# First block's L0 pooling computed straight from the transposed weights into four PSUM banks, with the spread, token-count and start-up schedules rearranged to suit

A Trainium2 kernel in raw Bass, reviewed for correctness before it was run.

## The reference

~~~python
import numpy as np
import jax
import jax.numpy as jnp
def _softmax(x, axis=-1):
    return jax.nn.softmax(x, axis=axis)
def _gelu(x):
    return jax.nn.gelu(x, approximate=True)
def _silu(x):
    return jax.nn.silu(x)
def _sigmoid(x):
    return jax.nn.sigmoid(x)
def _layernorm(x, axis=-1, eps=1e-05):
    m = jnp.mean(x, axis=axis, keepdims=True)
    v = jnp.var(x, axis=axis, keepdims=True)
    return (x - m) / jnp.sqrt(v + eps)
def _scatter_add(tgt, idx, src, axis=0):
    return tgt.at[idx].add(src)
def _segment_sum(src, seg, n):
    return jax.ops.segment_sum(src, seg, n)
kernel_name = 'mk_cond_resid_d4_seqx_r8_7f607d'
def setup_inputs(seed: int=0):
    np.random.seed(seed)
    _w = jnp.asarray
    def _rec_inputs():
        import jax
        import jax.numpy as jnp
        _rk = jax.random.key(seed)
        x = -0.0003929 + 0.9999 * jax.random.normal(jax.random.fold_in(_rk, 1), (128, 32, 128), jnp.float32)
        _lenS = 32 - jax.random.randint(jax.random.fold_in(_rk, 7), (128,), 0, max(1, 32 // 4) + 1, jnp.int32)
        _lenS2 = 32 - jax.random.randint(jax.random.fold_in(_rk, 8), (128,), 0, max(1, 32 // 4) + 1, jnp.int32)
        itok_B_0_2 = jax.random.randint(jax.random.fold_in(_rk, 11), (128,), 0, 3, jnp.int32)
        itok_Sx32_0_1023 = jax.random.randint(jax.random.fold_in(_rk, 13), (32, 32), 0, 128, jnp.int32)
        condB_uprev = -0.456674 + 0.753242 * jax.random.normal(jax.random.fold_in(_rk, 15), (128,), jnp.float32)
        itok_B_0_7 = jax.random.randint(jax.random.fold_in(_rk, 16), (128,), 0, 8, jnp.int32)
        itok_B_0_15 = jax.random.randint(jax.random.fold_in(_rk, 17), (128,), 0, 16, jnp.int32)
        _validS = jnp.arange(32)[None, :] < _lenS[:, None]
        _validS2 = jnp.arange(32)[None, :] < _lenS2[:, None]
        _causal = jnp.tril(jnp.ones((32, 32), dtype=bool))
        mask_SxS_bk0 = jnp.logical_not(jnp.broadcast_to(_validS[0:1, :], (32, 32)))
        mask_Sx32_bk1 = jnp.ones((32, 32), dtype=bool)
        return (x, itok_B_0_2, itok_Sx32_0_1023, condB_uprev, itok_B_0_7, itok_B_0_15, mask_SxS_bk0, mask_Sx32_bk1)
    x, itok_B_0_2, itok_Sx32_0_1023, condB_uprev, itok_B_0_7, itok_B_0_15, mask_SxS_bk0, mask_Sx32_bk1 = _rec_inputs()
    def _L0_cond_setup():
        import jax, jax.numpy as jnp
        import numpy as np
        NEG_INF = -1e+30
        key = jax.random.key(seed)
        k1, k2, k3, k4, k5 = jax.random.split(key, 5)
        B, S, D, A = (16, 128, 128, 32)
        hidden = jax.random.normal(k1, (B, S, D), dtype=jnp.float32)
        W1 = jax.random.normal(k2, (D, A), dtype=jnp.float32) / np.sqrt(D)
        b1 = jax.random.normal(k3, (A,), dtype=jnp.float32) * 0.01
        v = jax.random.normal(k4, (A,), dtype=jnp.float32) / np.sqrt(A)
        prompt_type_ids = jax.random.randint(k5, (B,), 0, 3, dtype=jnp.int32)
        return {'hidden': hidden, 'W1': W1, 'b1': b1, 'v': v, 'prompt_type_ids': prompt_type_ids}
    _L0_cond_all = _L0_cond_setup()
    _L0_cond_in = {k: v for k, v in _L0_cond_all.items() if k in ('W1', 'b1', 'v')}
    del _L0_cond_all
    def _L1_cond_setup():
        import jax, jax.numpy as jnp
        import numpy as np
        B, S, D, H = (4, 128, 128, 16)
        DH = D // H
        K_SPARSE = 32
        LAMBDA_MAX, ALPHA = (10.0, 5.0)
        SPARSE_THRESHOLD = 1.0
        key = jax.random.key(seed)
        ks = jax.random.split(key, 12)
        x = jax.random.normal(ks[0], (B, S, D), dtype=jnp.float32)
        prior_mask = jax.random.bernoulli(ks[1], 0.1, (S, S))
        prior_indices = jax.random.randint(ks[2], (S, K_SPARSE), 0, S)
        prior_index_mask = jax.random.bernoulli(ks[3], 0.9, (S, K_SPARSE))
        prior_index_mask = prior_index_mask.at[:, 0].set(True)
        u_prev = jax.random.normal(ks[4], (B, 1), dtype=jnp.float32)
        sc = 1.0 / np.sqrt(D)
        Wq = jax.random.normal(ks[5], (D, D), dtype=jnp.float32) * sc
        Wk = jax.random.normal(ks[6], (D, D), dtype=jnp.float32) * sc
        Wv = jax.random.normal(ks[7], (D, D), dtype=jnp.float32) * sc
        Wo = jax.random.normal(ks[8], (D, D), dtype=jnp.float32) * sc
        bq = jnp.zeros((D,), jnp.float32)
        bk = jnp.zeros((D,), jnp.float32)
        bv = jnp.zeros((D,), jnp.float32)
        bo = jnp.zeros((D,), jnp.float32)
        return {'x': x, 'prior_mask': prior_mask, 'prior_indices': prior_indices, 'prior_index_mask': prior_index_mask, 'u_prev': u_prev, 'Wq': Wq, 'bq': bq, 'Wk': Wk, 'bk': bk, 'Wv': Wv, 'bv': bv, 'Wo': Wo, 'bo': bo}
    _L1_cond_all = _L1_cond_setup()
    _L1_cond_in = {k: v for k, v in _L1_cond_all.items() if k in ('Wq', 'bq', 'Wk', 'bk', 'Wv', 'bv', 'Wo', 'bo')}
    del _L1_cond_all
    def _L2_cond_setup():
        import jax, jax.numpy as jnp
        import numpy as np
        B, S, D, F = (32, 64, 128, 512)
        R_COMMON, R_DOMAIN, E = (16, 16, 8)
        ALPHA = 2.0
        def _expert_lora(x, expert_ids, Wa, Wb):
            Ab = Wa[expert_ids]
            Bb = Wb[expert_ids]
            low = jnp.einsum('bsd,brd->bsr', x, Ab)
            return ALPHA * jnp.einsum('bsr,bor->bso', low, Bb)
        key = jax.random.key(seed)
        ks = jax.random.split(key, 12)
        sd = lambda k, shape: jax.random.normal(k, shape, dtype=jnp.float32) * (1.0 / np.sqrt(shape[-1]))
        return {'hidden_states': jax.random.normal(ks[0], (B, S, D), dtype=jnp.float32), 'expert_ids': jax.random.randint(ks[1], (B,), 0, E, dtype=jnp.int32), 'wi': sd(ks[2], (F, D)), 'wo': sd(ks[3], (D, F)), 'common_wi_a': sd(ks[4], (R_COMMON, D)), 'common_wi_b': sd(ks[5], (F, R_COMMON)), 'common_wo_a': sd(ks[6], (R_COMMON, F)), 'common_wo_b': sd(ks[7], (D, R_COMMON)), 'experts_wi_a': sd(ks[8], (E, R_DOMAIN, D)), 'experts_wi_b': sd(ks[9], (F, R_DOMAIN)) * jnp.ones((E, 1, 1)) * 0.0 + sd(ks[9], (E, F, R_DOMAIN)), 'experts_wo_a': sd(ks[10], (E, R_DOMAIN, F)), 'experts_wo_b': sd(ks[11], (E, D, R_DOMAIN))}
    _L2_cond_all = _L2_cond_setup()
    _L2_cond_in = {k: v for k, v in _L2_cond_all.items() if k in ('wi', 'wo', 'common_wi_a', 'common_wi_b', 'common_wo_a', 'common_wo_b', 'experts_wi_a', 'experts_wi_b', 'experts_wo_a', 'experts_wo_b')}
    del _L2_cond_all
    def _L3_cond_setup():
        import jax, jax.numpy as jnp
        import numpy as np
        B, N, DIM = (32, 128, 128)
        HID = 512
        PART = 32
        OUT = 128
        SHARED = OUT - PART
        E = 16
        key = jax.random.key(seed)
        ks = jax.random.split(key, 8)
        s = 0.02
        return {'x': jax.random.normal(ks[0], (B, N, DIM), dtype=jnp.float32), 'indices': jax.random.randint(ks[1], (B,), 0, E, dtype=jnp.int64), 'fc1_w': jax.random.normal(ks[2], (HID, DIM), dtype=jnp.float32) * s, 'fc1_b': jnp.zeros((HID,), dtype=jnp.float32), 'fc2_w': jax.random.normal(ks[3], (SHARED, HID), dtype=jnp.float32) * s, 'fc2_b': jnp.zeros((SHARED,), dtype=jnp.float32), 'experts_w': jax.random.normal(ks[4], (E, PART, HID), dtype=jnp.float32) * s, 'experts_b': jnp.zeros((E, PART), dtype=jnp.float32)}
    _L3_cond_all = _L3_cond_setup()
    _L3_cond_in = {k: v for k, v in _L3_cond_all.items() if k in ('fc1_w', 'fc1_b', 'fc2_w', 'fc2_b', 'experts_w', 'experts_b')}
    del _L3_cond_all
    return {'x': x, 'itok_B_0_2': itok_B_0_2, 'itok_Sx32_0_1023': itok_Sx32_0_1023, 'condB_uprev': condB_uprev, 'itok_B_0_7': itok_B_0_7, 'itok_B_0_15': itok_B_0_15, 'mask_SxS_bk0': mask_SxS_bk0, 'mask_Sx32_bk1': mask_Sx32_bk1, 'L0_cond_W1': _L0_cond_in['W1'], 'L0_cond_b1': _L0_cond_in['b1'], 'L0_cond_v': _L0_cond_in['v'], 'L1_cond_Wq': _L1_cond_in['Wq'], 'L1_cond_bq': _L1_cond_in['bq'], 'L1_cond_Wk': _L1_cond_in['Wk'], 'L1_cond_bk': _L1_cond_in['bk'], 'L1_cond_Wv': _L1_cond_in['Wv'], 'L1_cond_bv': _L1_cond_in['bv'], 'L1_cond_Wo': _L1_cond_in['Wo'], 'L1_cond_bo': _L1_cond_in['bo'], 'L2_cond_wi': _L2_cond_in['wi'], 'L2_cond_wo': _L2_cond_in['wo'], 'L2_cond_common_wi_a': _L2_cond_in['common_wi_a'], 'L2_cond_common_wi_b': _L2_cond_in['common_wi_b'], 'L2_cond_common_wo_a': _L2_cond_in['common_wo_a'], 'L2_cond_common_wo_b': _L2_cond_in['common_wo_b'], 'L2_cond_experts_wi_a': _L2_cond_in['experts_wi_a'], 'L2_cond_experts_wi_b': _L2_cond_in['experts_wi_b'], 'L2_cond_experts_wo_a': _L2_cond_in['experts_wo_a'], 'L2_cond_experts_wo_b': _L2_cond_in['experts_wo_b'], 'L3_cond_fc1_w': _L3_cond_in['fc1_w'], 'L3_cond_fc1_b': _L3_cond_in['fc1_b'], 'L3_cond_fc2_w': _L3_cond_in['fc2_w'], 'L3_cond_fc2_b': _L3_cond_in['fc2_b'], 'L3_cond_experts_w': _L3_cond_in['experts_w'], 'L3_cond_experts_b': _L3_cond_in['experts_b']}
def reference(x, itok_B_0_2, itok_Sx32_0_1023, condB_uprev, itok_B_0_7, itok_B_0_15, mask_SxS_bk0, mask_Sx32_bk1, L0_cond_W1, L0_cond_b1, L0_cond_v, L1_cond_Wq, L1_cond_bq, L1_cond_Wk, L1_cond_bk, L1_cond_Wv, L1_cond_bv, L1_cond_Wo, L1_cond_bo, L2_cond_wi, L2_cond_wo, L2_cond_common_wi_a, L2_cond_common_wi_b, L2_cond_common_wo_a, L2_cond_common_wo_b, L2_cond_experts_wi_a, L2_cond_experts_wi_b, L2_cond_experts_wo_a, L2_cond_experts_wo_b, L3_cond_fc1_w, L3_cond_fc1_b, L3_cond_fc2_w, L3_cond_fc2_b, L3_cond_experts_w, L3_cond_experts_b):
    import jax
    import jax.numpy as jnp
    def _L0_cond_ref(hidden, W1, b1, v, prompt_type_ids):
        import jax, jax.numpy as jnp
        import numpy as np
        NEG_INF = -1e+30
        B, S, D = hidden.shape
        attn_in = jnp.tanh(jnp.einsum('bsd,da->bsa', hidden, W1) + b1)
        scores = jnp.einsum('bsa,a->bs', attn_in, v)
        idx = jnp.arange(S)
        j = idx[:, None]
        l = idx[None, :]
        prefix_m = l <= j
        postfix_m = l >= j
        cloze_m = l != j
        pt = prompt_type_ids[:, None, None]
        mask = jnp.where(pt == 0, prefix_m[None], jnp.where(pt == 1, postfix_m[None], cloze_m[None]))
        masked_scores = jnp.where(mask, scores[:, None, :], NEG_INF)
        p = jax.nn.softmax(masked_scores, axis=-1)
        cnt = jnp.sum(mask, axis=-1).astype(hidden.dtype)
        pooled = jnp.einsum('bjl,bld->bjd', p, hidden) / cnt[..., None]
        return pooled
    def _L1_cond_ref(x, prior_mask, prior_indices, prior_index_mask, u_prev, Wq, bq, Wk, bk, Wv, bv, Wo, bo):
        import jax, jax.numpy as jnp
        import numpy as np
        B, S, D, H = (4, 128, 128, 16)
        DH = D // H
        K_SPARSE = 32
        LAMBDA_MAX, ALPHA = (10.0, 5.0)
        SPARSE_THRESHOLD = 1.0
        Bb, Ss, Dd = x.shape
        scale = 1.0 / jnp.sqrt(jnp.asarray(DH, x.dtype))
        def proj(W, b):
            return (x @ W.T + b).reshape(Bb, Ss, H, DH).transpose(0, 2, 1, 3)
        Q, K, V = (proj(Wq, bq), proj(Wk, bk), proj(Wv, bv))
        lam = LAMBDA_MAX * jnp.exp(-ALPHA * u_prev.reshape(Bb))
        use_sparse = lam >= SPARSE_THRESHOLD
        scores = jnp.einsum('bhqd,bhkd->bhqk', Q, K) * scale
        prior_bias = jnp.where(prior_mask[:Ss, :Ss], 0.0, -1.0).astype(x.dtype)
        bias = lam[:, None, None, None] * prior_bias[None, None]
        dense_out = jnp.einsum('bhqk,bhkd->bhqd', jax.nn.softmax(scores + bias, axis=-1), V)
        idx = prior_indices[:Ss]
        Kg = K[:, :, idx]
        Vg = V[:, :, idx]
        s_scores = jnp.einsum('bhsd,bhskd->bhsk', Q, Kg) * scale
        s_scores = jnp.where(prior_index_mask[:Ss][None, None], s_scores, jnp.asarray(-jnp.inf, x.dtype))
        sparse_out = jnp.einsum('bhsk,bhskd->bhsd', jax.nn.softmax(s_scores, axis=-1), Vg)
        out = jnp.where(use_sparse[:, None, None, None], sparse_out, dense_out)
        out = out.transpose(0, 2, 1, 3).reshape(Bb, Ss, Dd)
        return out @ Wo.T + bo
    def _L2_cond_ref(hidden_states, expert_ids, wi, wo, common_wi_a, common_wi_b, common_wo_a, common_wo_b, experts_wi_a, experts_wi_b, experts_wo_a, experts_wo_b):
        import jax, jax.numpy as jnp
        import numpy as np
        B, S, D, F = (32, 64, 128, 512)
        R_COMMON, R_DOMAIN, E = (16, 16, 8)
        ALPHA = 2.0
        def _expert_lora(x, expert_ids, Wa, Wb):
            Ab = Wa[expert_ids]
            Bb = Wb[expert_ids]
            low = jnp.einsum('bsd,brd->bsr', x, Ab)
            return ALPHA * jnp.einsum('bsr,bor->bso', low, Bb)
        x = hidden_states
        hidden_i = jnp.einsum('bsd,fd->bsf', x, wi)
        hidden_i += ALPHA * jnp.einsum('bsr,fr->bsf', jnp.einsum('bsd,rd->bsr', x, common_wi_a), common_wi_b)
        hidden_i += _expert_lora(x, expert_ids, experts_wi_a, experts_wi_b)
        hidden_i = jax.nn.relu(hidden_i)
        hidden_o = jnp.einsum('bsf,df->bsd', hidden_i, wo)
        hidden_o += ALPHA * jnp.einsum('bsr,dr->bsd', jnp.einsum('bsf,rf->bsr', hidden_i, common_wo_a), common_wo_b)
        hidden_o += _expert_lora(hidden_i, expert_ids, experts_wo_a, experts_wo_b)
        return hidden_o
    def _L3_cond_ref(x, indices, fc1_w, fc1_b, fc2_w, fc2_b, experts_w, experts_b):
        import jax, jax.numpy as jnp
        import numpy as np
        B, N, DIM = (32, 128, 128)
        HID = 512
        PART = 32
        OUT = 128
        SHARED = OUT - PART
        E = 16
        h = jax.nn.gelu(jnp.einsum('bnd,hd->bnh', x, fc1_w) + fc1_b, approximate=False)
        shared = jnp.einsum('bnh,sh->bns', h, fc2_w) + fc2_b
        We = experts_w[indices]
        be = experts_b[indices]
        expert_x = jnp.einsum('bnh,bph->bnp', h, We) + be[:, None, :]
        return jnp.concatenate([shared, expert_x], axis=-1)
    x = x + _L0_cond_ref(x, L0_cond_W1, L0_cond_b1, L0_cond_v, itok_B_0_2)
    x = x + _L1_cond_ref(x, mask_SxS_bk0, itok_Sx32_0_1023, mask_Sx32_bk1, condB_uprev[:, None], L1_cond_Wq, L1_cond_bq, L1_cond_Wk, L1_cond_bk, L1_cond_Wv, L1_cond_bv, L1_cond_Wo, L1_cond_bo)
    x = x + _L2_cond_ref(x, itok_B_0_7, L2_cond_wi, L2_cond_wo, L2_cond_common_wi_a, L2_cond_common_wi_b, L2_cond_common_wo_a, L2_cond_common_wo_b, L2_cond_experts_wi_a, L2_cond_experts_wi_b, L2_cond_experts_wo_a, L2_cond_experts_wo_b)
    x = x + _L3_cond_ref(x, itok_B_0_15, L3_cond_fc1_w, L3_cond_fc1_b, L3_cond_fc2_w, L3_cond_fc2_b, L3_cond_experts_w, L3_cond_experts_b)
    return x
_drawn_inputs = setup_inputs
def setup_inputs(seed=0):
    import zlib
    import numpy as np
    out = dict(_drawn_inputs(seed))
    spreads = {'L1_cond_bq': (0.0, 0.1),
     'L1_cond_bk': (0.0, 2.0),
     'L1_cond_bv': (0.0, 0.1),
     'L1_cond_bo': (0.0, 0.1),
     'L3_cond_fc1_b': (0.0, 2.0),
     'L3_cond_fc2_b': (0.0, 0.8),
     'L3_cond_experts_b': (0.0, 0.8)}
    factors = {'L0_cond_b1': 64.0}
    for name, (base, spread) in spreads.items():
        noise = np.random.default_rng([zlib.crc32(name.encode()), seed]).standard_normal(out[name].shape)
        drawn = base * np.exp(spread * noise) if base else spread * noise
        out[name] = jnp.asarray(drawn.astype(out[name].dtype))
    for name, factor in factors.items():
        out[name] = (out[name] * factor).astype(out[name].dtype)
    return out
~~~

## The kernel before

This version passed the check below.

Parts that the change does not touch are left out, as marked.

~~~python
from contextlib import ExitStack
import concourse.bass as bass
from concourse import mybir
F32 = mybir.dt.float32
F32R = mybir.dt.float32r
I32 = mybir.dt.int32
U8 = mybir.dt.uint8
ALU = mybir.AluOpType
ACT = mybir.ActivationFunctionType
AX = mybir.AxisListType
P = 128
B = 128
S = 32
D = 128
Q4 = P // S
G = 4
TOK = G * P
NBLK = B * S // TOK
ROWS = G * Q4
TILES = B // Q4
A0 = 32
TH = 3
H = 16
DH = D // H
HG = 4
H4 = H // HG
F = 512
FC = F // P
RANK = 16
E2 = 8
E3 = 16
PART = 32
SHARED = D - PART
SCALE = DH ** -0.5
NEG = -1e30
LAM_MAX, LAM_RATE, ALPHA = 10.0, 5.0, 2.0
# ... lines 37 to 40 left out
R_IA, R_IB, R_OA, R_OB, R_FB, R_END = 0, D, D + F, D + 2 * F, 2 * D + 2 * F, 3 * D + 2 * F
# ... lines 42 to 44 left out
EARLY = W_END + R_END + I_END
DMA_ROWS = [r for r in range(ROWS) if r % Q4 != Q4 - 1]
def cond_resid_kernel(nc, xt, xn, ints, bools, cols, attn_w, rank_w, ffn_w, fc2t, e3t, out):
    with ExitStack() as ctx:
        def sb(name, shape, dt=F32):
            return ctx.enter_context(nc.sbuf_tensor(name, shape, dt))
        def bank(name):
            return ctx.enter_context(nc.psum_tensor(name, [P, 512], F32))
        def sem(name):
            return ctx.enter_context(nc.semaphore(name))
# ... lines 55 to 77 left out
        neg_c = sb("neg_c", [P, TILES])
        masked = sb("masked", [P, TILES, S])
        cnt = sb("cnt", [P, TILES])
        idxm = sb("idxm", [P, S])
        mk = sb("mk", [P, 2 * S])
# ... lines 83 to 85 left out
        ntab = sb("ntab", [P, S])
        lam = sb("lam", [P, TILES])
        sparse = sb("sparse", [P, TILES])
        dense = sb("dense", [P, TILES])
        bias = sb("bias", [P, TILES, S])
        hits = bias
        oh2 = sb("oh2", [P, B])
# ... lines 93 to 97 left out
        under = sb("under", [P, B])
        xT, xN = sb("xT", [D, TOK]), sb("xN", [P, G, D])
        th = sb("th", [P, P])
        l0s = sb("l0s", [P, G, S])
# ... lines 102 to 104 left out
        poolP = sb("poolP", [P, G, P])
        poolT = sb("poolT", [P, G, S])
        x1T = sb("x1T", [D, TOK])
        bqk = sb("bqk", [P, 2])
        qT = sb("qT", [P, TOK])
        kb = sb("kb", [P, H4, TOK])
        vb = sb("vb", [P, G, H, Q4, DH + 1])
        sc = sb("sc", [P, 2, H, S])
        rmax = sb("rmax", [P, 2, H])
        ex = sb("ex", [P, 2, H, S])
        pt = sb("pt", [P, 2, H, S])
        rc = sb("rc", [P, 2, G, Q4])
        on = sb("on", [P, G, Q4, HG, DH])
        oT = sb("oT", [P, G, P])
        x2T = sb("x2T", [D, TOK])
        x2p = parts("x2", [D, TOK])
        lowm = sb("lowm", [P, TOK])
        lowp = parts("lowp", [P, TOK])
        outn = lowm[:, :].rearrange("p (g d) -> p g d", g=G)
        x3T = sb("x3T", [D, TOK])
        x3p = parts("x3", [D, TOK])
        x3bn = sb("x3bn", [P, 2, TOK])
        x3b, x3n = (x3bn[:, k, :] for k in range(2))
        btmp = x3bn[:, :, :].rearrange("p k (t s) -> p (k t) s", s=S)
        hT = sb("hT", [P, FC, TOK])
        hid = sb("hid", [P, FC, TOK])
        rw = sb("rw", [P, ROWS, FC, D])
        o_s = sb("o_s", [P, G, D])
        pA0, pA1, pS0, pS1, pV, pB0, pB1, pB2 = (
            bank(n) for n in ("pA0", "pA1", "pS0", "pS1", "pV", "pB0", "pB1", "pB2"))
        pS = [pS0, pS1]
        GIN = [pB1, pB2, pS0, pS1]
        WOUT = [[pB1, pA0, pB0, pB2], [pB1, pS0, pB0, pB2]]
        ld_cols, ld_ints, ld_bools, ld_scorer, ld_w1 = (
            sem("ld_cols"), sem("ld_ints"), sem("ld_bools"), sem("ld_scorer"), sem("ld_w1"))
        ld_attn, ld_rank, ld_ffn, ld_rw = sem("ld_attn"), sem("ld_rank"), sem("ld_ffn"), sem("ld_rw")
        ld_xT, ld_xN, st_out = sem("ld_xT"), sem("ld_xN"), sem("st_out")
        prep = sem("prep")
        w_high, w_low = sem("w_high"), sem("w_low")
        prep_act, prep_pe, prep_pool = sem("prep_act"), sem("prep_pe"), sem("prep_pool")
        ids_sb = sem("ids_sb")
        tables, vblk_sb, busy_sb = sem("tables"), sem("vblk_sb"), sem("busy_sb")
        h_ps, th_sb, s_ps = sem("h_ps"), sem("th_sb"), sem("s_ps")
        l0_step, l0_exp, spread_sb, pool_ps, x1_sb = (
            sem("l0_step"), sem("l0_exp"), sem("spread_sb"), sem("pool_ps"), sem("x1_sb"))
        q_ps, k_ps, v_ps = sem("q_ps"), sem("k_ps"), sem("v_ps")
        bqk_sb, q_sb, k_sb, v_sb = sem("bqk_sb"), sem("q_sb"), sem("k_sb"), sem("v_sb")
        sc_begun, sc_ps, sc_sb, mx_sb = sem("sc_begun"), sem("sc_ps"), sem("sc_sb"), sem("mx_sb")
        sub_sb, ex_sb, pt_sb, pv_ps = sem("sub_sb"), sem("ex_sb"), sem("pt_sb"), sem("pv_ps")
        rc_sb, on_sb, o_sb = sem("rc_sb"), sem("on_sb"), sem("o_sb")
        wo_ps, x2_sb, x2h_sb, x2l_sb = sem("wo_ps"), sem("x2_sb"), sem("x2h_sb"), sem("x2l_sb")
# ... lines 156 to 169 left out
        N_FFN, N_RW = 2, 1 + FC
        PREP_VEC = [0]
        def bias_steps(first, last):
# ... lines 173 to 178 left out
            return ((b, by_token(ltab), by_tile(sparse), ALU.mult),
                    (t, by_token(ntab), by_tile(dense), ALU.mult), (b, b, t, ALU.add))
        block = ctx.enter_context(nc.Block())
        @block.sync
        def _(sp):
            def load_xT(i):
                at(sp, x1_sb, i)
                sp.dma_start(xT[:, :], xt[i]).then_inc(ld_xT, 16)
            def load_xN(i):
                at(sp, pool_ps, i)
                sp.dma_start(xN[:, :, :], xn[i]).then_inc(ld_xN, 16)
            def load_x(i):
                load_xT(i)
# ... lines 192 to 234 left out
        def _(pool):
# ... lines 236 to 299 left out
            def biased_x3(i):
                at(pool, x3l_sb, i + 1)
                at(pool, x3t_ps, i)
                pool.tensor_tensor(x3b[:, :].rearrange("p (r s) -> p r s", s=S),
                                   x3T[:, :].rearrange("p (r s) -> p r s", s=S),
                                   fbias[:, bass.ds(ROWS * i, ROWS)].unsqueeze(2).to_broadcast([P, ROWS, S]),
                                   ALU.add).then_inc(x3b_sb, 1)
            def expert_weights(i, part):
                if isinstance(i, int) and i == NBLK - 1:
# ... lines 309 to 327 left out
            halves = cols_s[:, C_HEAD:C_HEAD + H4].rearrange("p (k o) -> p k o", k=2)
            pool.tensor_tensor(emask[:, :], halves[:, :, 0], halves[:, :, 1], ALU.add).then_inc(bpair_sb, 1)
            pool.wait_ge(bpair_sb, 1)
            pool.tensor_tensor(emask[:, :], emask[:, :], emask[:, :], ALU.add).then_inc(bpair_sb, 1)
            subtract_max(0, 0)
            subtract_max(0, 1)
# ... lines 334 to 368 left out
        def _(act):
# ... lines 370 to 372 left out
            act.wait_ge(ld_cols, 16)
            act.activation(lam[:, :], cols_s[:, C_U:C_U + TILES], ACT.Exp, scale=-LAM_RATE).then_inc(prep_act, 1)
            def tanh(i):
                at(act, h_ps, i + 1)
                act.activation(th[:, :], pV[:, 0:P], ACT.Tanh, bias=scorer_s[:, 0:1]).then_inc(th_sb, 1)
            def l0_exps(i):
                at(act, l0_step, L0_STEPS * i + 3)
                act.activation(l0e[:, :, :], l0s[:, :, :], ACT.Exp).then_inc(l0_exp, 1)
            def spread_weights(i):
                at(act, l0_step, L0_STEPS * (i + 1))
                at(act, pool_ps, i)
                for q in range(Q4):
                    k = slice(S * q, S * q + S)
                    act.activation(poolP[k, :, k], poolT[k, :, :], ACT.Copy).then_inc(spread_sb, 1)
            def queries(i):
                at(act, q_ps, i + 1)
                at(act, sc_ps, HG * i)
                act.activation(qT[:, :], pA1[:, :], ACT.Identity, bias=bqk[:, 0:1]).then_inc(q_sb, 1)
            def values(i):
                at(act, v_ps, i + 1)
                for q in range(Q4):
                    part = slice(S * q, S * q + S)
                    act.activation(vb[part, :, :, q, 0:DH].rearrange("p g h d -> p (g h) d"),
                                   pV[part, :].rearrange("p (n d) -> p n d", d=DH), ACT.Copy).then_inc(v_sb, 1)
            def exps(i, g):
                t = G * i + g
# ... lines 399 to 401 left out
            def relu(i, c):
                at(act, hid_ps, FC * i + c + 1)
                act.activation(hid[:, c, :], [pB1, pB2, pB0, pB1][c][:, :], ACT.Relu).then_inc(hid_sb, 1)
            def gelu(i, c):
                at(act, g_ps, FC * i + c + 1)
                act.activation(hT[:, c, :], GIN[c][:, :], ACT.Gelu,
                               bias=cols_s[:, C_FC1B + c:C_FC1B + c + 1]).then_inc(g_sb, 1)
            def out_rows(i):
                at(act, out_ps, G * (i + 1))
                act.activation(outn[:, :, :].rearrange("p g d -> p (g d)"), pB2[:, :], ACT.Copy).then_inc(outn_sb, 1)
            def out_factor():
                act.wait_ge(aT_ps, 1)
                act.activation(aT[:, :], pA1[:, :], ACT.Copy).then_inc(aT_sb, 1)
            def expert_out(half, j):
                act.wait_ge(weff_ps, Q4 * half + j + 1)
# ... lines 417 to 419 left out
            def x2_high(i):
                at(act, x2_sb, i + 1)
                act.activation(x2p[0][:, :], x2T[:, :], ACT.Copy).then_inc(x2h_sb, 1)
            def table(n, function):
                at(act, tables, 2 * n - (2 if function is ACT.Exp else 1))
                act.activation(spare[:, :], cols_s[:, C_IOTA:C_IOTA + 1], function).then_inc(tables, 1)
            def weight_highs(to, first, width):
                act.activation(ffn_p[0][:, to:to + width], ffn_s[:, first:first + width], ACT.Copy).then_inc(w_high, 1)
            def token_major(i, ps=pB0):
                at(act, x3t_ps, i + 1)
                act.activation(x3n[:, :], ps[:, :], ACT.Copy).then_inc(x3n_sb, 1)
            def next_x():
                act.wait_ge(x1_sb, 1)
                act.dma_start(xT[:, :], xt[1]).then_inc(ld_xT, 16)
                act.wait_ge(pool_ps, 1)
                act.dma_start(xN[:, :, :], xn[1]).then_inc(ld_xN, 16)
            for hg in range(HG):
                k = slice(S * hg, S * hg + S)
                act.activation(bqk[k, :], cols_s[k, C_BQ:C_BK + HG].rearrange("p (b a) -> p a b", b=2)[:, hg, :],
                               ACT.Copy).then_inc(bqk_sb, 1)
            act.wait_ge(ld_scorer, 32)
            tanh(0)
            l0_exps(0)
            act.wait_ge(busy_sb, 2)
            spread_weights(0)
            act.wait_ge(prep, P_COUNT)
            act.activation(ltab[:, :], ctab[:, :], ACT.Ln).then_inc(prep_act, 1)
            next_x()
            act.wait_ge(bqk_sb, HG)
            queries(0)
            act.activation(spare[:, :], cols_s[:, C_IOTA:C_IOTA + 1], ACT.Exp).then_inc(prep_act, 1)
            act.wait_ge(prep_act, 3)
            act.wait_ge(prep_pool, 1 + Q4)
            values(0)
            act.wait_ge(ld_ffn, 16 * N_FFN)
            weight_highs(N_EIA, W_EIA, P + F)
            exps(0, 0)
            weight_highs(N_FC1, W_FC1, F)
            exps(0, 1)
            out_factor()
            tanh(1)
            exps(0, 2)
            l0_exps(1)
            expert_out(0, 0)
            expert_out(0, 1)
            exps(0, 3)
            expert_out(0, 2)
            expert_out(0, 3)
            spread_weights(1)
            act.wait_ge(prep, P_PRODUCTS)
            weight_highs(N_I, W_I, F)
# ... lines 471 to 474 left out
            x2_high(0)
            def step_of(n, last, next_block=True):
                queries(n)
                table(n, ACT.Exp)
# ... lines 479 to 494 left out
                if next_block:
                    spread_weights(n + 1)
                out_rows(n - 1)
                x2_high(n)
# ... lines 499 to 506 left out
            out_rows(NBLK - 1)
            token_major(NBLK - 2, pA1)
            for c in range(FC):
                gelu(NBLK - 1, c)
            act.wait_ge(res_sb, NBLK - 1)
            token_major(NBLK - 1)
        @block.tensor
        def _(pe):
            mm = pe.matmul
            def keep_busy(n, ps, w):
                for _ in range(n):
                    mm(ps[:, :], w[:, 0:P], w[:, 0:TOK], start=True, stop=True)
            def scorer_in(i):
                at(pe, ld_xT, 16 * (i + 1))
                at(pe, x2_sb, i - 1)
                rows = xT[:, :].rearrange("p (g q s) -> p g q s", g=G, q=Q4)
                for q in range(Q4):
                    last = mm(pV[S * q:S * q + S, 0:P], w1_s[:, 0:A0], rows[:, :, q, :], start=True, stop=True)
                last.then_inc(h_ps, 1)
            def scorer_out(i):
                at(pe, th_sb, i + 1)
                at(pe, q_sb, i)
                mm(pA1[:, 0:P], vblk[:, :], th[:, :], start=True, stop=True).then_inc(s_ps, 1)
            def pooling(i):
                at(pe, ld_xN, 16 * (i + 1))
                at(pe, spread_sb, Q4 * (i + 1))
                at(pe, k_sb, i)
                for g in range(G):
                    last = mm(pA0[:, P * g:P * g + P], xN[:, g, :], poolP[:, g, :], start=True, stop=True)
                last.then_inc(pool_ps, 1)
            def project(i, ps, w, done):
                at(pe, x1_sb, i + 1)
                mm(ps[:, :], w[:, :], x1T[:, :], start=True, stop=True).then_inc(done, 1)
            def queries(i):
                project(i, pA1, wq_s, q_ps)
            def keys(i):
                project(i, pA0, wk_s, k_ps)
            def values(i):
                at(pe, th_sb, (1 if i == 0 else min(i + 2, NBLK)) if isinstance(i, int) else i + 2)
                for g in range(G):
                    last = mm(pV[:, P * g:P * g + P], x1T[:, P * g:P * g + P], wv_s[:, :], start=True, stop=True)
                last.then_inc(v_ps, 1)
            def by_head(ps):
                return ps[:, :].rearrange("p (h g t) -> p h g t", h=H4, g=G)
            def scores(i, pair):
                if pair == 0:
                    at(pe, q_sb, i + 1)
# ... lines 554 to 558 left out
                for g in range(G):
                    for q in range(Q4):
                        row = slice(P * g + S * q, P * g + S * q + S)
                        for u in range(2):
                            k = slice(S * (2 * pair + u), S * (2 * pair + u) + S)
                            last[u] = mm(by_head(pS[u])[S * q:S * q + S, :, g, :], qT[k, row], kb[k, :, row],
                                         start=True, stop=True)
                last[0].then_inc(sc_ps, 1)
                last[1].then_inc(sc_ps, 1)
            def weigh(i, hg):
# ... lines 569 to 574 left out
                for g in range(G):
                    for h4 in range(H4):
                        at_col = (hg % 2) * G * w + g * w
                        last = mm(pV[S * h4:S * h4 + S, at_col:at_col + w], pt[:, hg % 2, G * h4 + g, :],
                                  vb[:, g, H4 * hg + h4, :, :], start=True, stop=True)
                last.then_inc(pv_ps, 1)
            def attn_out(i):
                at(pe, o_sb, i + 1)
                mm(pV[:, :], wo_s[:, :], oT[:, :, :], start=True, stop=True).then_inc(wo_ps, 1)
            def parts3(ps, w, x, start, stop, low=None):
                mm(ps, w[0], x[0], start=start, stop=False)
                mm(ps, w[1], x[0], start=False, stop=False)
                if low is not None:
# ... lines 588 to 595 left out
            HID = [pB1, pB2, pB0, pB1]
            def low(i):
                at(pe, x2h_sb, i + 1)
                at(pe, x3_sb, 2 * i - 1)
                parts3(pB0[:, :], weight(N_EIA), whole(x2p), True, True, (x2l_sb, i + 1)).then_inc(low_ps, 1)
            def hidden(i, c):
                if c == 1:
# ... lines 603 to 608 left out
            def hidden_expert(i, c):
                at(pe, low_sb, 2 * (i + 1))
                parts3(HID[c][:, :], weight(N_EIB, c), whole(lowp), False, True, (lowl_sb, i + 1)).then_inc(hid_ps, 1)
            def out_rows(i, *groups):
                for g in groups:
# ... lines 614 to 665 left out
            def fc1(i):
# ... lines 667 to 674 left out
                for c in range(FC - 1):
                    mm(GIN[c][:, :], weight(N_FC1, c)[0], x3p[1][:, :], start=False, stop=True).then_inc(g_ps, 1)
                parts3(GIN[FC - 1][:, :], weight(N_FC1, FC - 1), whole(x3p), True, True).then_inc(g_ps, 1)
            def token_major(i, ps=pB0):
                at(pe, x3b_sb, i + 1)
                if not (isinstance(i, int) and i >= NBLK - 2):
# ... lines 681 to 683 left out
                last.then_inc(x3t_ps, 1)
            def final(i, g, ps=pB2):
                if g == 0:
                    at(pe, rw_sb, ROWS * (i + 1))
                    at(pe, g_sb, FC * (i + 1))
                for c in range(FC):
                    for q in range(Q4):
                        tok = slice(P * g + S * q, P * g + S * q + S)
                        last = mm(ps[S * q:S * q + S, P * g:P * g + P], hT[:, c, tok],
                                  rw[:, Q4 * g + q, c, :], start=(c == 0), stop=(c == FC - 1))
                if ps is not pB2:
                    last.then_inc(row_ps, 1)
                elif g == G - 1:
                    last.then_inc(fin_ps, 1)
            LAST = [pV, pA1, pA0, pB1]
            def final_by_chunk(i):
# ... lines 700 to 702 left out
                for c in range(FC):
                    at(pe, g_sb, FC * i + c + 1)
                    for g in range(G):
                        for q in range(Q4):
                            tok = slice(P * g + S * q, P * g + S * q + S)
                            last = mm(LAST[g][S * q:S * q + S, 0:P], hT[:, c, tok],
                                      rw[:, Q4 * g + q, c, :], start=(c == 0), stop=(c == FC - 1))
                        if c == FC - 1:
                            last.then_inc(end_ps, 1)
            def factor(first, width):
                return rank_s[0:RANK, first:first + width]
            def prepare_wi():
                mm(pB0[:, :], factor(R_IA, D), factor(R_IB, F), start=True, stop=True).then_inc(prep_pe, 1)
            def prepare_wo():
                for c in range(FC):
                    last = mm(pB1[:, P * c:P * c + P], factor(R_OA + P * c, P), factor(R_OB, D), start=True, stop=True)
                last.then_inc(prep_pe, 1)
                mm(pB2[:, 0:1], wo_s[:, :], cols_s[:, C_BV:C_BV + 1], start=True, stop=True).then_inc(prep_pe, 1)
            def prepare_last_bias():
                pe.wait_ge(ids_sb, IDS_OH3)
                mm(pB2[:, P:P + B], rank_s[:, R_FB:R_END], oh3[:, :], start=True, stop=True).then_inc(prep_pe, 1)
            pe.wait_ge(busy_sb, 1)
            keep_busy(9, pS0, x2p[0])
            pe.wait_ge(ld_w1, 16)
            pe.sem_inc(fin_ps, 1)
            scorer_in(0)
            keep_busy(2, pS0, x2p[0])
            pe.wait_ge(vblk_sb, 1 + Q4)
            scorer_out(0)
            keep_busy(14, pS0, x2p[0])
            pooling(0)
            keep_busy(2, pS0, x2p[0])
            pe.wait_ge(ld_attn, 16)
            keys(0)
            queries(0)
            values(0)
            pe.wait_ge(ld_rank, 16)
            pe.wait_ge(ld_cols, 16)
            prepare_wo()
            keep_busy(3, pS0, x2p[0])
            scores(0, 0)
            keep_busy(3, pA0, x2p[0])
            prepare_wi()
            prepare_last_bias()
            keep_busy(4, pA0, x2p[0])
            scores(0, 1)
            keep_busy(3, pA0, x2p[0])
            base_out(0, 0)
            out_factor()
            pe.wait_ge(v_sb, Q4)
            scorer_in(1)
            base_out(0, 1)
            pe.wait_ge(th_sb, 2)
# ... lines 756 to 771 left out
            pe.wait_ge(weff_sb, 5)
            pooling(1)
            pe.wait_ge(weff_sb, 6)
            keep_busy(4, pS0, ffn_p[0])
            def step_of(n, last, next_block=True):
                if last is None:
                    pe.wait_ge(weff_sb, 2 * Q4)
# ... lines 779 to 843 left out
        def _(dve):
# ... lines 845 to 858 left out
            def mask_tokens(first, last):
                n = last - first
                step(tt(masked[:, first:last, :], cols_s[:, C_SIGN:C_SIGN + S].unsqueeze(1).to_broadcast([P, n, S]),
                        neg_c[:, first:last].unsqueeze(2).to_broadcast([P, n, S]), ALU.is_equal))
            def count_tokens(first, last):
                c = cnt[:, first:last]
                step(dve.tensor_reduce(c, masked[:, first:last, :], AX.X, ALU.add))
                step(ts(c, c, -1.0, float(S), ALU.mult, ALU.add))
            def prepare_hits():
                dve.wait_ge(ids_sb, IDS_IDX)
                step(tt(hits[:, :, :], idxm[:, :].unsqueeze(1).to_broadcast([P, S, S]),
                        cols_s[:, C_IOTA:C_IOTA + S].unsqueeze(2).to_broadcast([P, S, S]), ALU.is_equal))
            def prepare_counts():
                step(dve.tensor_reduce(ntab[:, :], hits[:, :, :], AX.X, ALU.add))
                step(ts(ctab[:, :], ntab[:, :], 1.0, None, ALU.max))
                assert PREP_VEC[0] == P_COUNT
                step(ts(ztab[:, :], ntab[:, :], -0.5, -2 * NEG, ALU.add, ALU.mult))
                step(ts(ntab[:, :], mk[:, 0:S], -1.0, None, ALU.add))
            def prepare_bias():
                dve.wait_ge(prep_act, 2)
                dve.wait_ge(ids_sb, IDS_LAM)
                step(tt(ltab[:, :], ltab[:, :], ztab[:, :], ALU.min))
                for args in bias_steps(0, G):
                    step(tt(*args))
            def later_bias(first, last):
                for args in bias_steps(first, last):
                    step(tt(*args))
            def prepare_product(first, ps, n):
                dve.wait_ge(prep_pe, n)
                dve.wait_ge(ld_ffn, 16 * N_FFN)
                w = ffn_s[:, first:first + F]
                step(stt(w, ps[:, :], ALPHA, w, ALU.mult, ALU.add))
            def prepare_biases():
                dve.wait_ge(prep_pe, 4)
                step(tt(bo_eff[:, :], pB2[:, 0:1], cols_s[:, C_BO:C_BO + 1], ALU.add))
                step(dve.tensor_copy(fbias[:, :], pB2[:, P:P + B]))
                assert PREP_VEC[0] == P_FBIAS
            def pool_weights(i, part):
                n = L0_STEPS * i
                if part == 0:
                    at(dve, s_ps, i + 1)
                    stt(l0s[:, :, :], masked[:, bass.ds(G * i, G), :], NEG,
                        pA1[:, 0:P].rearrange("p (g l) -> p g l", g=G), ALU.mult, ALU.add).then_inc(l0_step, 1)
                    at(dve, l0_step, n + 1)
                    dve.tensor_reduce(l0m[:, :], l0s[:, :, :], AX.X, ALU.max).then_inc(l0_step, 1)
                    at(dve, l0_step, n + 2)
                    tt(l0s[:, :, :], l0s[:, :, :], l0m[:, :].unsqueeze(2).to_broadcast([P, G, S]),
                       ALU.subtract).then_inc(l0_step, 1)
                    return
                at(dve, l0_exp, i + 1)
                dve.tensor_reduce(l0d[:, :], l0e[:, :, :], AX.X, ALU.add).then_inc(l0_step, 1)
                at(dve, l0_step, n + 4)
                tt(l0r[:, :], l0d[:, :], cnt[:, bass.ds(G * i, G)], ALU.mult).then_inc(l0_step, 1)
                at(dve, l0_step, n + 5)
                dve.reciprocal(l0c[:, :], l0r[:, :]).then_inc(l0_step, 1)
                at(dve, l0_step, n + 6)
                tt(l0e[:, :, :], l0e[:, :, :], l0c[:, :].unsqueeze(2).to_broadcast([P, G, S]),
                   ALU.mult).then_inc(l0_step, 1)
                at(dve, l0_step, n + 7)
                at(dve, spread_sb, Q4 * i)
                dve.transpose(poolT[:, :, :], l0e[:, :, :]).then_inc(l0_step, 1)
            def x1(i):
                at(dve, pool_ps, i + 1)
                at(dve, x2_sb, i)
                tt(x1T[:, :], pA0[:, :], xT[:, :], ALU.add).then_inc(x1_sb, 1)
            def keys(i):
                at(dve, k_ps, i + 1)
                stt(kb[:, :, :], pA0[:, :].unsqueeze(1).to_broadcast([P, H4, TOK]), bqk[:, 1:2],
                    cols_s[:, C_HEAD:C_HEAD + H4].unsqueeze(2).to_broadcast([P, H4, TOK]),
                    ALU.add, ALU.mult).then_inc(k_sb, 1)
            def score_max(i, g):
                t = G * i + g
                at(dve, sc_ps, t + 1)
                at(dve, ex_sb, t - 1)
                stt(sc[:, g % 2, :, :].rearrange("p (h g) t -> p h (g t)", h=H4),
                    pS[g % 2][:, :].rearrange("p (h t) -> p h t", h=H4), SCALE,
                    bias[:, bass.ds(G * i, G), :].rearrange("p (o g) t -> p o (g t)", o=1).to_broadcast([P, H4, P]),
                    ALU.mult, ALU.add).then_inc(sc_sb, 1)
                at(dve, sc_sb, t + 1)
                dve.tensor_reduce(rmax[:, g % 2, :], sc[:, g % 2, :, :], AX.X, ALU.max).then_inc(mx_sb, 1)
            def turn(i, g):
                t = G * i + g
                at(dve, ex_sb, t + 1)
                at(dve, pv_ps, t - 1)
                dve.transpose(pt[:, g % 2, :, :], ex[:, g % 2, :, :]).then_inc(pt_sb, 1)
            def normalise(i, pair):
                n = G // 2 * i + pair
                at(dve, pv_ps, 2 * n + 2)
                sums = pV[:, 0:2 * H * (DH + 1)].rearrange("p (n d) -> p n d", d=DH + 1)
                dve.reciprocal(rc[:, :, :, :].rearrange("p u g q -> p (u g q)"), sums[:, :, DH]).then_inc(rc_sb, 1)
                at(dve, rc_sb, n + 1)
                for u in range(2):
                    tt(on[:, :, :, 2 * pair + u, :],
                       sums[:, H * u:H * u + H, 0:DH].rearrange("p (g q) d -> p g q d", q=Q4),
                       rc[:, u, :, :].unsqueeze(3).to_broadcast([P, G, Q4, DH]), ALU.mult).then_inc(on_sb, 1)
# ... lines 954 to 957 left out
            def x2(i):
                at(dve, wo_ps, i + 1)
                stt(x2T[:, :], pV[:, :], bo_eff[:, 0:1], x1T[:, :], ALU.add, ALU.add).then_inc(x2_sb, 1)
            def x2_low(i):
                at(dve, x2h_sb, i + 1)
                tt(x2p[1][:, :], x2T[:, :], x2p[0][:, :], ALU.subtract).then_inc(x2l_sb, 1)
            def rows_of(x, i):
                return x[:, bass.ds(ROWS * i, ROWS)].unsqueeze(2).to_broadcast([P, ROWS, S])
            def by_row(x):
                return x[:, :].rearrange("p (r s) -> p r s", s=S)
            def mask_low(i):
                at(dve, low_ps, i + 1)
                tt(by_row(lowm), by_row(pB0), rows_of(oh2, i), ALU.mult).then_inc(low_sb, 1)
                at(dve, low_sb, 2 * i + 1)
                dve.tensor_copy(lowp[0][:, :], lowm[:, :]).then_inc(low_sb, 1)
                at(dve, low_sb, 2 * i + 2)
                tt(lowp[1][:, :], lowm[:, :], lowp[0][:, :], ALU.subtract).then_inc(lowl_sb, 1)
            def x3(i):
                at(dve, outT_ps, i + 1)
                tt(x3T[:, :], pB0[:, :], x2T[:, :], ALU.add).then_inc(x3_sb, 1)
                at(dve, x3_sb, 2 * i + 1)
                dve.tensor_copy(x3p[0][:, :], x3T[:, :]).then_inc(x3_sb, 1)
                at(dve, x3_sb, 2 * i + 2)
                tt(x3p[1][:, :], x3T[:, :], x3p[0][:, :], ALU.subtract).then_inc(x3l_sb, 1)
            def result(i):
                at(dve, fin_ps, i + 2)
                at(dve, x3n_sb, i + 1)
                at(dve, st_out, 16 * (i + 1))
                tt(o_s[:, :, :].rearrange("p g d -> p (g d)"), pB2[:, :], x3n[:, :], ALU.add).then_inc(res_sb, 1)
            dve.memset(x2p[0][:, :].bitcast(F32), 1.0).then_inc(busy_sb, 1)
            dve.memset(poolP[:, :, :], 0.0).then_inc(busy_sb, 1)
            dve.wait_ge(busy_sb, 2)
            def result_from(i, ps):
                at(dve, x3n_sb, i + 1)
                at(dve, st_out, 16 * (i + 1))
                tt(o_s[:, :, :].rearrange("p g d -> p (g d)"), ps[:, :], x3n[:, :], ALU.add).then_inc(res_sb, 1)
            def result_of_group(g):
                at(dve, end_ps, g + 1)
                if g == 0:
                    at(dve, x3n_sb, NBLK)
                    at(dve, st_out, 16 * NBLK)
                tt(o_s[:, g, :], [pV, pA1, pA0, pB1][g][:, 0:P], x3n[:, P * g:P * g + P], ALU.add).then_inc(end_sb, 1)
            prepare_pooling()
            pool_weights(0, 0)
            pool_weights(0, 1)
            x1(0)
            prepare_hits()
            prepare_counts()
            dve.wait_ge(bqk_sb, HG)
            keys(0)
            prepare_bias()
            score_max(0, 0)
            score_max(0, 1)
            prepare_product(W_O, pB1, 1)
            assert PREP_VEC[0] == P_WO
            turn(0, 0)
            score_max(0, 2)
            prepare_product(W_I, pB0, 3)
            assert PREP_VEC[0] == P_PRODUCTS
            prepare_biases()
            turn(0, 1)
            score_max(0, 3)
            count_tokens(G, TILES)
            pool_weights(1, 0)
            turn(0, 2)
            normalise(0, 0)
            pool_weights(1, 1)
            turn(0, 3)
            normalise(0, 1)
            later_bias(G, 2 * G)
            x2(0)
            x1(1)
            x2_low(0)
            def step_of(n, last, next_block=True):
                if last is not None:
                    x2_low(n - 1)
                if last is None:
                    dve.wait_ge(ids_sb, IDS_END)
                mask_low(n - 1)
                keys(n)
                if next_block:
                    pool_weights(n + 1, 0)
                score_max(n, 0)
                score_max(n, 1)
                if last is not None:
                    result(last)
                turn(n, 0)
                score_max(n, 2)
                turn(n, 1)
                score_max(n, 3)
                turn(n, 2)
                normalise(n, 0)
                if next_block:
                    pool_weights(n + 1, 1)
                if last is None:
                    later_bias(2 * G, TILES)
                turn(n, 3)
                normalise(n, 1)
                x3(n - 1)
                x2(n)
                if next_block:
                    x1(n + 1)
            step_of(1, None)
            with dve.Fori(2, NBLK - 1) as n:
                step_of(n, n - 2)
            step_of(NBLK - 1, NBLK - 3, False)
            x2_low(NBLK - 1)
            mask_low(NBLK - 1)
            x3(NBLK - 1)
            dve.wait_ge(row_ps, G)
            result_from(NBLK - 2, pA0)
            for g in range(G):
                result_of_group(g)
IDS_IDX = 7
IDS_LAM = 11
IDS_OH3 = 15
IDS_END = 21
P_INTS = 1
P_COUNT = 9
P_WO = 16
P_PRODUCTS = 17
P_FBIAS = 19
L0_STEPS = 8
def kernel(**inputs):
    import numpy as np
# ... lines 1083 to 1087 left out
    def quads(x):
        return np.tile(x, (Q4, 1))
    def by_tile(x):
        return np.repeat(x.reshape(TILES, Q4).T, S, axis=0)
    x = a["x"]
    ints = np.zeros((P, I_END), np.int32)
# ... lines 1094 to 1102 left out
    cols[:, C_IOTA:C_IOTA + S] = np.arange(S)[None, :]
    cols[:, C_U:C_U + TILES] = by_tile(a["condB_uprev"])
    cols[:, C_HEAD:C_HEAD + H4] = ((p % S) // DH)[:, None] == np.arange(H4)[None, :]
    cols[:, C_BQ:C_BQ + HG] = quads(a["L1_cond_bq"].reshape(HG, S).T)
# ... lines 1107 to 1113 left out
    cols[0:TH * A0, C_B1] = np.tile(a["L0_cond_b1"], TH)
    cols[0:TH * A0, C_V:C_V + P] = np.tile(a["L0_cond_v"][:, None], (TH, P))
    cols[:, C_IDENT:C_END] = np.eye(P)
    attn_w = np.concatenate([np.tile(a["L0_cond_W1"], (1, TH)), a["L1_cond_Wq"].T, a["L1_cond_Wk"].T,
# ... lines 1118 to 1142 left out
    for name in arrays:
        arrays[name] = ca(arrays[name])
        args[name] = nc.dram_tensor(name + "_dram", arrays[name].shape, mybir.dt.from_np(arrays[name].dtype),
                                    kind="ExternalInput").ap()
    out = nc.dram_tensor("out_dram", (NBLK, P, G, D), F32, kind="ExternalOutput").ap()
# ... lines 1148 to 1152 left out
~~~

## The change

The start-up path to the first `x1T` is shortened. Block 0 no longer waits for ScalarE to spread `poolT` into the block-diagonal `poolP`; sixteen K=32 matmuls read `poolT` directly, each 32-row group writing its own PSUM bank, and one VectorE add gathers the four banks into `x1T`. The four banks become one tensor so that a single instruction can read them, and the `spread_sb` counts move down by one block. Part of the token counting is also moved out of the crowded first block into the second.

~~~diff
--- before.py
+++ after.py
@@ -129,10 +129,11 @@
         hT = sb("hT", [P, FC, TOK])
         hid = sb("hid", [P, FC, TOK])
         rw = sb("rw", [P, ROWS, FC, D])
         o_s = sb("o_s", [P, G, D])
-        pA0, pA1, pS0, pS1, pV, pB0, pB1, pB2 = (
-            bank(n) for n in ("pA0", "pA1", "pS0", "pS1", "pV", "pB0", "pB1", "pB2"))
+        pooled = ctx.enter_context(nc.psum_tensor("pooled", [P, Q4, 512], F32))
+        pA0, pA1, pS0, pS1 = (pooled[:, q, :] for q in range(Q4))
+        pV, pB0, pB1, pB2 = (bank(n) for n in ("pV", "pB0", "pB1", "pB2"))
         pS = [pS0, pS1]
         GIN = [pB1, pB2, pS0, pS1]
         WOUT = [[pB1, pA0, pB0, pB2], [pB1, pS0, pB0, pB2]]
         ld_cols, ld_ints, ld_bools, ld_scorer, ld_w1 = (
@@ -440,9 +441,8 @@
             act.wait_ge(ld_scorer, 32)
             tanh(0)
             l0_exps(0)
             act.wait_ge(busy_sb, 2)
-            spread_weights(0)
             act.wait_ge(prep, P_COUNT)
             act.activation(ltab[:, :], ctab[:, :], ACT.Ln).then_inc(prep_act, 1)
             next_x()
             act.wait_ge(bqk_sb, HG)
@@ -526,11 +526,19 @@
             def scorer_out(i):
                 at(pe, th_sb, i + 1)
                 at(pe, q_sb, i)
                 mm(pA1[:, 0:P], vblk[:, :], th[:, :], start=True, stop=True).then_inc(s_ps, 1)
+            def first_pooling():
+                pe.wait_ge(ld_xN, 16)
+                pe.wait_ge(l0_step, L0_STEPS)
+                for g in range(G):
+                    for q in range(Q4):
+                        k = slice(S * q, S * q + S)
+                        last = mm(pooled[:, q, S * g:S * g + S], xN[k, g, :], poolT[k, g, :], start=True, stop=True)
+                last.then_inc(pool_ps, 1)
             def pooling(i):
                 at(pe, ld_xN, 16 * (i + 1))
-                at(pe, spread_sb, Q4 * (i + 1))
+                at(pe, spread_sb, Q4 * i)
                 at(pe, k_sb, i)
                 for g in range(G):
                     last = mm(pA0[:, P * g:P * g + P], xN[:, g, :], poolP[:, g, :], start=True, stop=True)
                 last.then_inc(pool_ps, 1)
@@ -728,11 +736,11 @@
             scorer_in(0)
             keep_busy(2, pS0, x2p[0])
             pe.wait_ge(vblk_sb, 1 + Q4)
             scorer_out(0)
-            keep_busy(14, pS0, x2p[0])
-            pooling(0)
-            keep_busy(2, pS0, x2p[0])
+            keep_busy(12, pS0, x2p[0])
+            first_pooling()
+            keep_busy(2, pV, x2p[0])
             pe.wait_ge(ld_attn, 16)
             keys(0)
             queries(0)
             values(0)
@@ -914,14 +922,19 @@
                 at(dve, l0_step, n + 6)
                 tt(l0e[:, :, :], l0e[:, :, :], l0c[:, :].unsqueeze(2).to_broadcast([P, G, S]),
                    ALU.mult).then_inc(l0_step, 1)
                 at(dve, l0_step, n + 7)
-                at(dve, spread_sb, Q4 * i)
+                at(dve, spread_sb, Q4 * (i - 1))
                 dve.transpose(poolT[:, :, :], l0e[:, :, :]).then_inc(l0_step, 1)
             def x1(i):
                 at(dve, pool_ps, i + 1)
                 at(dve, x2_sb, i)
                 tt(x1T[:, :], pA0[:, :], xT[:, :], ALU.add).then_inc(x1_sb, 1)
+            def first_x1():
+                dve.wait_ge(pool_ps, 1)
+                by_slot = lambda x: x[:, :].rearrange("p (g q s) -> p q g s", g=G, q=Q4)
+                tt(by_slot(x1T), pooled[:, :, 0:P].rearrange("p q (g s) -> p q g s", g=G), by_slot(xT),
+                   ALU.add).then_inc(x1_sb, 1)
             def keys(i):
                 at(dve, k_ps, i + 1)
                 stt(kb[:, :, :], pA0[:, :].unsqueeze(1).to_broadcast([P, H4, TOK]), bqk[:, 1:2],
                     cols_s[:, C_HEAD:C_HEAD + H4].unsqueeze(2).to_broadcast([P, H4, TOK]),
@@ -999,10 +1012,10 @@
                 tt(o_s[:, g, :], [pV, pA1, pA0, pB1][g][:, 0:P], x3n[:, P * g:P * g + P], ALU.add).then_inc(end_sb, 1)
             prepare_pooling()
             pool_weights(0, 0)
             pool_weights(0, 1)
-            x1(0)
             prepare_hits()
+            first_x1()
             prepare_counts()
             dve.wait_ge(bqk_sb, HG)
             keys(0)
             prepare_bias()
@@ -1016,9 +1029,9 @@
             assert PREP_VEC[0] == P_PRODUCTS
             prepare_biases()
             turn(0, 1)
             score_max(0, 3)
-            count_tokens(G, TILES)
+            count_tokens(G, 2 * G)
             pool_weights(1, 0)
             turn(0, 2)
             normalise(0, 0)
             pool_weights(1, 1)
@@ -1050,8 +1063,9 @@
                 if next_block:
                     pool_weights(n + 1, 1)
                 if last is None:
                     later_bias(2 * G, TILES)
+                    count_tokens(2 * G, TILES)
                 turn(n, 3)
                 normalise(n, 1)
                 x3(n - 1)
                 x2(n)
~~~

## The check

The check is the build for the chip, then a run in the instruction-level simulator with its race detector on. The run must end, and the outputs must be finite and agree with the reference within bounds. The ways it can end:

A. it passes
B. a data race: two accesses to the same memory (SBUF, PSUM or DRAM) that nothing orders, a PSUM bank conflict among them
C. a semaphore race: a wait that different increments can meet, or an increment or clear that is not ordered with a wait and can change what the wait sees
D. deadlock or hang: instructions wait on each other for ever, whether the build finds the cycle, the simulator stops, or the run times out
E. NaN or inf turns up in an output or on the way
F. wrong values: finite, but they differ from the reference by more than the check allows
G. a read of memory that was never written or still holds another tile's data, or an access out of bounds
H. the build refuses the kernel: no space, an operand or instruction that the hardware rules do not allow, or a check of the builder such as low-precision accumulation
I. the chip stops the program with an error

## The review, before the run

**PSUM layout.** `pooled` is [P, 4, 512] F32, four banks; with `pV`, `pB0`, `pB1` and `pB2` that makes eight. `pA0` to `pS1` become access patterns, sliced as `x3b` already was.

**First pooling, values.** The old column P*g+S*q+j of `pA0` summed over rows S*q..S*q+31 only, because `poolP` is block diagonal. The new matmul puts the same sum at `pooled[:, q, S*g+j]`. `first_x1` reads it as "p q (g s) -> p q g s" against "p (g q s) -> p q g s", so indices agree. Each operand has three free dimensions, which the Trainium skill's page on DVE scalar operands gives as the tensor_tensor layout.

**First pooling, banks.** Row group q always writes bank q, so different row tiles never share a bank here; the PSUM page of the Trainium skill says that they cannot access the same bank at the same time. `start=True` on disjoint columns is harmless because nothing accumulates.

**First pooling, ordering.**
- `pA1` is read by the first step of `pool_weights(0, 0)`; PE waits for `l0_step` 8, and the transpose is exactly the eighth increment.
- `keep_busy(2, pV, ...)` comes after `scorer_out(0)` waited for `th_sb`, so `tanh(0)` has read `pV`.
- `keys(0)` and `queries(0)` wait for `x1_sb` before rewriting `pA0` and `pA1`; the next writes of `pS0` and `pS1` follow in PE order.

**`spread_sb`.** Block 0 contributes nothing now; block i ends at 4*i. `pooling(i)` waits for `Q4 * i`, and the transpose for block i waits for `Q4 * (i - 1)`. For i=1 that is zero, but DVE has already waited for `pool_ps` 1 in `first_x1`, so PE has finished with `poolT`. `spread_weights(1)` still follows `busy_sb` 2, so the zeros in `poolP` are in place.

**`prep`.** P_COUNT=9, P_WO=16, P_PRODUCTS=17 and P_FBIAS=19 are all reached before the moved counting. The two extra steps come later and affect no visible wait. Moving `prepare_hits` ahead of `first_x1` makes no visible cycle.

**`cnt`, the place that deserves the least trust.** Before, `count_tokens(G, TILES)` filled `cnt[:, 4:32]` ahead of all later pooling. Now block 0 fills only `cnt[:, 4:8]`. Columns 8 to 31 are filled in `step_of(1, None)`, where the order is:

1. `pool_weights(n + 1, 1)` with n=1, so block 2;
2. `later_bias(2 * G, TILES)`;
3. `count_tokens(2 * G, TILES)`.

Part 1 for i=2 executes `tt(l0r[:, :], l0d[:, :], cnt[:, bass.ds(G * i, G)], ALU.mult)`, which reads `cnt[:, 8:12]`. DVE issues in program order, so this precedes the write. `cnt` has its own SBUF tensor. `prepare_pooling` is not shown, but the old later call started at G, which implies that only columns 0 to 3 are counted there.

So `cnt[:, 8:12]` has never been written. The simulator holds NaN there, and `l0r`, its reciprocal `l0c`, `l0e`, `poolT`, `poolP` and then block 2's `x1T` all depend on it. No semaphore count catches this, and no race report is likely, since the misordered accesses sit on one engine with a wait on the read's `l0_step` before the write. Blocks 3 to 7 would have valid counts, because the write lands before the loop starts.

The cause is a read before the first write. It should appear as NaN in the L0 weights of block 2; a report that names the unwritten read itself is the close alternative.

Chances: A 3%, B 2%, C 1%, D 1%, E 53%, F 2%, G 36%, H 2%, I 0%.

Forecast: E

## The result

The version produced NaN or inf.

~~~text
NonfiniteError: l0c has 8192 nonfinite elements, 50%
~~~

## The repair

A later version passed the same check. Against the failing version:

~~~diff
--- before.py
+++ after.py
@@ -1054,23 +1054,24 @@
                 score_max(n, 1)
                 if last is not None:
                     result(last)
                 turn(n, 0)
                 score_max(n, 2)
                 turn(n, 1)
                 score_max(n, 3)
                 turn(n, 2)
                 normalise(n, 0)
+                if last is None:
+                    count_tokens(2 * G, TILES)
                 if next_block:
                     pool_weights(n + 1, 1)
                 if last is None:
                     later_bias(2 * G, TILES)
-                    count_tokens(2 * G, TILES)
                 turn(n, 3)
                 normalise(n, 1)
                 x3(n - 1)
                 x2(n)
                 if next_block:
                     x1(n + 1)
             step_of(1, None)
             with dve.Fori(2, NBLK - 1) as n:
                 step_of(n, n - 2)
~~~

## Which parts matter

Each of these was run through the same check:

- only the part of the repair at lines 1063 to 1063 (from `if next_block:`) of the failing version: passed the check
- only the part of the repair at lines 1067 to 1067 (from `count_tokens(2 * G, TILES)`) of the failing version: produced NaN or inf, as before

## Why

The fault is an order of calls on VectorE in `step_of(1, None)`. The version that passed called `count_tokens(G, TILES)` in block 0's section, before any pooling of a later block, so `cnt[:, 4:32]` was complete in time. The change split it. `count_tokens(G, 2 * G)` stayed there and fills columns 4 to 7. `count_tokens(2 * G, TILES)`, for columns 8 to 31, went into `step_of` behind `pool_weights(n + 1, 1)` and `later_bias(2 * G, TILES)`.

With n=1 that pooling call is `pool_weights(2, 1)`. Its step `tt(l0r[:, :], l0d[:, :], cnt[:, bass.ds(G * i, G)], ALU.mult)` has i=2 and G=4, so it reads `cnt[:, 8:12]`. VectorE has not yet run the call that computes those counts. `l0c` is the reciprocal of `l0r` and scales `l0e`.

The message fits the next multiply. It reads `l0c[:, :].unsqueeze(2).to_broadcast([P, G, S])`, which is 128 × 4 × 32 = 16384 elements, and 8192 is 50% of that. Divided by S=32, 256 of the 512 reciprocals were nonfinite.

The 50% says something about what `cnt` held. If all of `cnt[:, 8:12]` had been unwritten memory, the report should have come at the read of `cnt`, before `l0c`. Half of `l0c`, with `l0c` named, fits finite leftovers better: `cnt` zero in half the places, `l0r` zero there, and an inf from the reciprocal. Set-up code that uses `cnt` as scratch could leave such values. `prepare_pooling` is not printed and the checker's rules for testing operands are not shown, so this is an inference.

The repair has two parts. The added lines, `if last is None:` with `count_tokens(2 * G, TILES)` before `pool_weights(n + 1, 1)`, passed when run alone. They are the cure: the true counts are now in place when block 2 reads them, and no check is weakened. The condition holds only in `step_of(1, None)`, so nothing is added to the loop.

Removing the later call, run alone, still "produced NaN or inf, as before". It is tidying: with both calls present, the second recomputes the same counts from `masked`, and that version passed.

`first_pooling`, the four-bank `pooled` tensor, `first_x1` and the shifted `spread_sb` counts stay in the version that passed, so they have no part in this failure.

The evidence does not settle what `cnt[:, 8:12]` held, nor whether the nonfinite elements were NaN or inf.

## On a chip

Yes. The Trainium skill's TensorE page says VectorE's queue is strict FIFO, and the code places the read before the count, so a chip would also divide block 2's pooling weights by whatever `cnt[:, 8:12]` held: wrong weights wherever that differs from the true count, and nonfinite ones where it is zero if the reciprocal of zero is inf. No chip run is shown.

## The review in hindsight

The review forecast E and named the place. What decided it was listing the calls of `step_of(1, None)` in order and putting i=2 into `bass.ds(G * i, G)`, which gives `cnt[:, 8:12]` read before `count_tokens(2 * G, TILES)`. It also saw that no semaphore count would catch the fault and that a race report was unlikely, because both accesses sit on one engine with a wait between them.

One claim was firmer than the visible code allowed: "So `cnt[:, 8:12]` has never been written. The simulator holds NaN there". The old call's start at G shows that the counts of those columns were not computed earlier. It does not show that nothing else stored into `cnt`, and `prepare_pooling` was not visible. The result, half of `l0c` rather than all of it, points to leftover finite values rather than to unwritten memory. The 36% given to G rested on that claim.

The parts it cleared, namely the banks, the `spread_sb` counts and the gather in `first_x1`, all remain in the version that passed.

## What to carry to other kernels

When a preparation step is split or moved later, list every reader of each slice it fills, put the real index into the reader, and check that the new call precedes the first one. Software-pipelined code reads ahead: a step numbered n that calls work for n + 1 needs the data of block n + 1 within step n. Where no wait ties the reader to its producer, as here, a consumer issued before its producer on the same engine need not show as a hang or a race, so read the order of the calls. The right order is not sufficient by itself: on a chip a VectorE read that directly follows a VectorE write of the same data still needs a wait or an explicit drain. Compare the count in a nonfinite report with the operand's shape, broadcast included, since a fraction below 100% may point to stale values rather than memory that was never written.
